# A change to a kernel

A Trainium2 kernel in raw Bass. Each change is traced through the code before it is run; then its result is given, and at the end why.

## The inputs

From the reference program:

~~~python
kernel_name = 'mk_gnn_preln_d2_gnn_r32_ea6f09'
~~~

The reference program's inputs, by name, type and shape:

~~~text
x: float32 [128, 768]
src: int32 [2048]
dst: int32 [2048]
edge_attr_256: float32 [2048, 256]
L0_gnn_Wn: float32 [768, 768]
L0_gnn_bn: float32 [768]
L0_gnn_We: float32 [768, 256]
L0_gnn_be: float32 [768]
L0_gnn_W1: float32 [3, 768, 1536]
L0_gnn_b1: float32 [3, 768]
L0_gnn_ln_g: float32 [3, 768]
L0_gnn_ln_b: float32 [3, 768]
L0_gnn_W2: float32 [3, 768, 768]
L0_gnn_b2: float32 [3, 768]
L0_gnn_Wqkv: float32 [2304, 768]
L0_gnn_bqkv: float32 [2304]
L0_gnn_Wo: float32 [768, 768]
L0_gnn_bo: float32 [768]
L1_gnn_W: float32 [64, 64]
L1_gnn_attn_l: float32 [1, 12, 64]
L1_gnn_attn_r: float32 [1, 12, 64]
L1_gnn_W_res: float32 [64, 64]
~~~

## The kernel

This version passes the check below. Parts that the changes do not touch are left out, as marked.

~~~python
from contextlib import ExitStack
import concourse.bass as bass
from concourse import mybir
ALU = mybir.AluOpType
# ... lines 5 to 10 stand in the diff
D = 768
DE = 256
E = 2048
L = 3
C = D // 128
HC = C // 2
HF = D // 2
ET = E // 128
NH0, DH0 = 8, 96
NH1, DH1 = 12, 64
QG = HF // DH0
ZG = 4
NG = NH1 // ZG
EPS = 1e-5
# ... lines 25 to 40 stand in the diff
            return ctx.enter_context(nc.sbuf_tensor(name, shape, dt))
        def sem(name):
            return ctx.enter_context(nc.semaphore(name))
        banks = [ctx.enter_context(nc.psum_tensor(f"bank{i}", [128, 512], F32)) for i in range(8)]
        ring = sb("ring", [128, SLOTS, GU, HF])
        we_sb = sb("we_sb", [128, DE // 128, D])
        wo_slot = GROUPS % SLOTS
        wo_slots = -(-NH0 * D // (GU * HF))
# ... lines 49 to 55 stand in the diff
            for s in shape[1:]:
                size *= s
            words = size if dt == F32 else (size + 1) // 2
            flat = shared[0:shape[0], taken[when]:taken[when] + words]
            taken[when] += words
            if dt != F32:
                flat = flat.bitcast(dt)[:, 0:size]
            if len(shape) == 3:
                return flat.rearrange("p (a b) -> p a b", a=shape[1])
            if len(shape) == 4:
# ... lines 66 to 97 stand in the diff
        rstd = sb("rstd", [128, 1])
# ... lines 99 to 106 stand in the diff
        kT = sb("kT", [DH0, 2, QG, 128])
        top = sb("top", [128, 2, QG])
        ntop = sb("ntop", [128, 2, QG])
        probs = share("late", [128, 2, QG, 128])
# ... lines 111 to 119 stand in the diff
        vlr = sb("vlr", [128, C * 2 * NH1])
        a_parts = sb("a_parts", [96, 128], BF16)
        a_mid = sb("a_mid", [2 * NH1, 128], BF16)
# ... lines 123 to 145 stand in the diff
        bias_split = sem("bias_split")
        ef_psum, count_psum, vlr_psum = sem("ef_psum"), sem("count_psum"), sem("vlr_psum")
        ef_ready, count_ready, vlr_ready = sem("ef_ready"), sem("count_ready"), sem("vlr_ready")
        wbd_zero = sem("wbd_zero")
        edge_psum, edge_ready = sem("edge_psum"), sem("edge_ready")
# ... lines 151 to 158 stand in the diff
        score_psum, top_ready, exp_ready = sem("score_psum"), sem("top_ready"), sem("exp_ready")
        probs_ready, probsT_psum, probsT_ready = sem("probs_ready"), sem("probsT_psum"), sem("probsT_ready")
        attn_psum, attn_ready = sem("attn_psum"), sem("attn_ready")
        o_psum = sem("o_psum")
        a_psum, a_ready = sem("a_psum"), sem("a_ready")
        ft_psum, ft_ready, res_ready = sem("ft_psum"), sem("ft_ready"), sem("res_ready")
# ... lines 165 to 195 stand in the diff
                sp.wait_ge(y_ready, g + 1)
                cs = slice(g * ZG * DH1, (g + 1) * ZG * DH1)
                sp.dma_start(out[:, cs], y[:, cs]).then_inc(stored, 16)
            sp.wait_ge(stored, 16 * NG)
        @block.gpsimd
        def _(pool):
# ... lines 202 to 222 stand in the diff
                    pool.wait_ge(pool_c, n)
                    nc.gpsimd.affine_select(out=t[:], in_=t[:], compare_op=ALU.not_equal, fill=1.0,
                                            base=-32 * part - off, pattern=[[-1, NH1], [0, 128]],
                                            channel_multiplier=1).then_inc(pool_c, 1)
# ... lines 227 to 256 stand in the diff
            def xhat_turn(n):
                for c in range(C):
                    if c % HC == 0:
                        pe.wait_ge(xhat_ready, 2 * n + c // HC + 1)
                    mm = pe.transpose(banks[4 + c // HC][:, c % HC * 128:(c % HC + 1) * 128],
                                      xhat[:, c * 128:(c + 1) * 128], ident[:])
                    if c % HC == HC - 1:
                        mm.then_inc(xhatT_psum, 1)
            def nodes_turn(ver, half):
                pe.wait_ge(nodes_ready, 2 * ver + half + 1)
                for c in range(half * HC, (half + 1) * HC):
# ... lines 268 to 349 stand in the diff
                    pe.wait_ge(qkT_ready, i - 1)
                for h in range(QG):
                    mm = pe.transpose(banks[4 + i % 2][0:DH0, h * 128:(h + 1) * 128],
# ... lines 353 to 366 left out
            def attend(g):
# ... lines 368 to 372 left out
                mm.then_inc(attn_psum, 1)
            def project_out(half, g):
# ... lines 375 to 407 stand in the diff
                pe.wait_ge(hT_ready, C * (1 + L) + c + 1)
                mm = pe.matmul(banks[0][0:2 * NH1, 0:128], vlr[:, c * 2 * NH1:(c + 1) * 2 * NH1], hT[:, c, :],
                               start=c == 0, stop=c == C - 1)
            mm.then_inc(a_psum, 1)
# ... lines 412 to 414 left out
            for c in range(C):
                o = banks[1 + c // 2][:, c % 2 * 256:c % 2 * 256 + 256]
# ... lines 417 to 423 stand in the diff
                bank = banks[zb[g]]
                hs = slice(g * ZG, (g + 1) * ZG)
# ... lines 426 to 428 left out
                for h in range(ZG):
                    mm = pe.matmul(bank[:, h * 128:(h + 1) * 128], sel_l[:, g * ZG + h, :], a_parts[:],
# ... lines 431 to 461 stand in the diff
                    rs = slice(half * DH1, (half + 1) * DH1)
                    act.dma_start(wbd[rs, t, rs], gat_wt[t]).then_inc(in_wbd, 16)
# ... lines 464 to 466 left out
            def turned_relu(n, l=None):
                for c in range(C):
                    if c % HC == 0:
                        act.wait_ge(xhatT_psum, 2 * n + c // HC + 1)
                    src = banks[4 + c // HC][:, c % HC * 128:(c % HC + 1) * 128]
# ... lines 472 to 502 stand in the diff
            def exps(g):
                act.wait_ge(top_ready, g + 1)
                for h in range(QG):
                    ins = nc.scalar.activation(probs[:, g, h, :], banks[6 + g][:, h * 128:(h + 1) * 128], ACT.Exp,
                                               bias=ntop[:, g, h:h + 1], scale=SCALE,
                                               accum_out=psum_[:, g, h:h + 1])
                ins.then_inc(exp_ready, 1)
# ... lines 510 to 522 stand in the diff
            for b in range(NG):
                act.wait_ge(ft_psum, b + 1)
                src = banks[1 + b][:].rearrange("p (c t h o) -> p c t h o", c=2, t=2, h=2)
# ... lines 526 to 534 left out
        def _(dve):
            links = [0]
            def link(ins):
                links[0] += 1
                ins.then_inc(vchain, 1)
# ... lines 540 to 551 stand in the diff
                V.bn_aggr(mv[:], stats[:].rearrange("p a b -> p (a b)")).then_inc(stats_ready, 1)
            def normalise(n, halves):
                dve.wait_ge(std_ready, n + 1)
                link(V.reciprocal(rstd[:], std[:]))
# ... lines 556 to 582 stand in the diff
            for half in range(2):
                rs = slice(half * DH1, (half + 1) * DH1)
                for t in range(2):
# ... lines 586 to 614 stand in the diff
            def qkT_out(i):
                dve.wait_ge(qkT_psum, i + 1)
                V.tensor_copy((qT if i % 2 == 0 else kT)[:, i // 2, :, :],
                              banks[4 + i % 2][0:DH0, :].rearrange("p (h n) -> p h n", h=QG)).then_inc(qkT_ready, 1)
# ... lines 619 to 622 left out
            def divide(g):
                dve.wait_ge(exp_ready, g + 1)
                link(V.reciprocal(prec[:, g, :], psum_[:, g, :]))
                V.tensor_tensor(probs[:, g, :, :], probs[:, g, :, :],
                                prec[:, g, :].unsqueeze(2).to_broadcast([128, QG, 128]), ALU.mult).then_inc(probs_ready, 1)
            def attn_out(g):
# ... lines 629 to 640 stand in the diff
            attn_out(1)
# ... lines 642 to 646 left out
            aggregate_stats()
# ... lines 648 to 654 stand in the diff
            V.tensor_copy(a_parts[32:32 + R, :], a_rest[:])
            link(V.tensor_copy(a_mid[:], a_rest[:]))
            V.tensor_tensor(a_parts[64:64 + R, :], a_rest[:], a_mid[:], ALU.subtract).then_inc(a_ready, 1)
# ... lines 658 to 693 left out
def kernel(**inputs):
    import numpy as np
# ... lines 696 to 710 stand in the diff
        "idx": np.stack([a["src"].reshape(128, ET), a["dst"].reshape(128, ET)], 1),
        "ef": a["edge_attr_256"].reshape(128, ET, DE),
# ... lines 713 to 721 stand in the diff
    }
# ... lines 723 to 729 left out
~~~

## The check

Each version is built for the chip and then run in the instruction-level simulator with its race detector on. The run must end, and the outputs must be finite and agree with the reference within bounds. A version can fail by a data race, a semaphore race, a deadlock, NaN or inf, wrong values, a read of memory that it has not written, or a refusal by the build. The simulator fills memory that was never written with NaN and refuses most reads of bytes that still belong to an earlier tile.

## Change 1, to the kernel above

~~~diff
--- before.py
+++ after.py
@@ -5,6 +5,7 @@
 ACT = mybir.ActivationFunctionType
 AX = mybir.AxisListType
 F32 = mybir.dt.float32
+F32R = mybir.dt.float32r
 BF16 = mybir.dt.bfloat16
 I32 = mybir.dt.int32
 N = 128
@@ -25,16 +26,23 @@
 SCALE = DH0 ** -0.5
 SLOPE = 0.2
 MASKED = -1e30
-GU = 6
+JU = 3
+GU = 2 * JU
 SLOTS = 8
-U_N = 2 * C
-U_1 = 4 * C
-U_L = U_1 + U_N
-GROUPS = (U_N + L * U_L + 6 * C) // GU
-BIAS = {"n": 0, "1": D, "2": D + L * D, "qkv": D + 2 * L * D, "o": 4 * D + 2 * L * D}
+JSLOTS = 4
+G_N = 2
+G_1, G_2 = 4, 2
+G_L = G_1 + G_2
+G_QKV = 6
+GROUPS = G_N + L * G_L + G_QKV
+J_L = 2 * G_1
+JOBS = [(G_N + l * G_L + i // 2, i % 2) for l in range(L) for i in range(J_L)]
+JOBS += [(GROUPS - G_QKV + i // 2, i % 2) for i in range(2 * G_QKV)]
+BIAS = {"n": (0, 0), "1": (0, D), "2": (32, 0), "o": (32, L * D), "qkv": (64, 0)}
+BW = (L + 1) * D
 BT = 5 * D + 2 * L * D
 BR = BT // 128
-def build(nc, x, idx, ef, wstream, we, wo, biases, be, ln_cols, gat_w, gat_wt, gat_attn, out):
+def build(nc, x, idx, ef, wstream, we, wo, biases, cols_in, gat_w, gat_wt, gat_attn, out):
     ctx = ExitStack()
     with ctx:
         def sb(name, shape, dt=F32):
@@ -49,7 +57,7 @@
         assert wo_slot + wo_slots <= SLOTS
         wo_sb = ring[0:DH0].rearrange("p s u f -> p (s u f)")[
             :, wo_slot * GU * HF:wo_slot * GU * HF + NH0 * D].rearrange("p (h f) -> p h f", h=NH0)
-        shared = sb("shared", [128, ET * DE + ET * 128 + ET * 64 + (ET * 129 + 1) // 2])
+        shared = sb("shared", [128, ET * DE + ET * 128 + ET * 64 + ET * 64])
         taken = {"early": 0, "late": 0}
         def share(when, shape, dt=F32):
             size = 1
@@ -66,32 +74,38 @@
                 return flat.rearrange("p (a b c) -> p a b c", a=shape[1], b=shape[2])
             return flat
         ef_sb = share("early", [128, ET, DE])
+        late_at = [(wo_slot + wo_slots) * GU * HF]
+        def late(shape):
+            size = shape[1] * (shape[2] if len(shape) == 3 else 1)
+            flat = ring[0:shape[0]].rearrange("p s u f -> p (s u f)")[:, late_at[0]:late_at[0] + size]
+            late_at[0] += size
+            assert late_at[0] <= SLOTS * GU * HF
+            return flat if len(shape) == 2 else flat.rearrange("p (a b) -> p a b", a=shape[1])
+        w_hi = sb("w_hi", [128, JSLOTS, JU, HF], F32R)
+        w_lo = sb("w_lo", [128, JSLOTS, JU, HF], F32R)
         x_sb = sb("x_sb", [128, D])
         idx_sb = sb("idx_sb", [128, 2, ET], I32)
         idxf = sb("idxf", [128, 2, ET])
-        iota = sb("iota", [128, 128])
+        iota = sb("iota", [128, 128], BF16)
         ident = sb("ident", [128, 128])
         identb = sb("identb", [128, 128], BF16)
-        ones3 = sb("ones3", [3, 128], BF16)
-        onesc = sb("onesc", [128, 1], BF16)
+        ones = sb("ones", [128, 128], BF16)
         eps = sb("eps", [128, 1])
         oh_dst = share("early", [128, ET, 128])
         oh_dstb = share("early", [128, ET, 128], BF16)
-        oh_srcb = share("early", [128, ET, 129], BF16)
+        oh_srcb = share("early", [128, ET, 128], BF16)
         ef_sumT = sb("ef_sumT", [128, DE // 128, 128])
         countT = sb("countT", [128, 128])
-        degree = sb("degree", [128, 1])
+        degree = sb("degree", [128, 128])
         diag = sb("diag", [128, 128])
         mixT = sb("mixT", [128, 128])
         mask = sb("mask", [128, 128], BF16)
-        degree_row = sb("degree_row", [1, 128])
-        be_sb = sb("be_sb", [1, D])
         edgeT = sb("edgeT", [128, C, 128])
-        cols = sb("cols", [128, 2, L * C])
+        cols = sb("cols", [128, 2 * L + 1, C])
         bias_sb = sb("bias_sb", [BR, 128])
         bias_p = sb("bias_p", [BR, 3, 128], BF16)
         bias_r = sb("bias_r", [BR, 2, 128])
-        brow = sb("brow", [3, BT], BF16)
+        brow = sb("brow", [64 + 3, BW], BF16)
         stats = sb("stats", [128, 2, 6])
         mv = sb("mv", [128, 2])
         std = sb("std", [128, 1])
@@ -99,8 +113,11 @@
         xhat = sb("xhat", [128, D])
         hT = sb("hT", [128, C, 128])
         nodes = sb("nodes", [128, D])
-        nodesT = sb("nodesT", [128, C, 128])
-        aggT = sb("aggT", [128, C, 128])
+        nodesT_hi = sb("nodesT_hi", [128, C, 128], F32R)
+        nodesT_lo = sb("nodesT_lo", [128, C, 128], F32R)
+        agg = xhat[:].rearrange("p (c n) -> p c n", c=C)
+        aggT_hi = sb("aggT_hi", [128, C, 128], F32R)
+        aggT_lo = sb("aggT_lo", [128, C, 128], F32R)
         qk = share("late", [128, 4, HF])
         v = share("late", [128, 2, HF])
         qT = sb("qT", [DH0, 2, QG, 128])
@@ -111,9 +128,9 @@
         psum_ = sb("psum_", [128, 2, QG])
         prec = sb("prec", [128, 2, QG])
         probsT = share("late", [128, 2, QG, 128])
-        attnT = sb("attnT", [DH0, NH0, 128])
+        attnT = late([DH0, NH0, 128])
         xn = sb("xn", [128, D])
-        x1 = sb("x1", [128, D])
+        x1 = late([128, D])
         w2x = sb("w2x", [DH1, 128])
         attn_lr = sb("attn_lr", [DH1, 2 * NH1])
         wbd = sb("wbd", [128, 2, 128])
@@ -123,23 +140,24 @@
         a_rest = sb("a_rest", [2 * NH1, 128])
         sel_l = sb("sel_l", [96, NH1, 128], BF16)
         sel_r = sb("sel_r", [96, NH1, 128], BF16)
-        ft = sb("ft", [128, NH1, DH1 + 1])
-        res = sb("res", [128, NH1, DH1])
+        ft = late([128, NH1, DH1 + 1])
+        res = late([128, NH1, DH1])
         zl = share("late", [128, NH1, 128])
         nzm = sb("nzm", [128, NH1])
         w = share("late", [128, NH1, 128])
-        wT = sb("wT", [128, NH1, 128])
+        wT = late([128, NH1, 128])
         den = sb("den", [128, NH1])
         rden = sb("rden", [128, NH1])
-        agg1 = sb("agg1", [128, NH1, DH1])
-        y = sb("y", [128, D])
+        agg1 = late([128, NH1, DH1])
+        y = late([128, D])
         in_x, in_idx, in_we, in_wo, in_small, in_bias, in_brow, in_gat, in_wbd = map(
             sem, ["in_x", "in_idx", "in_we", "in_wo", "in_small", "in_bias", "in_brow", "in_gat", "in_wbd"])
         in_ef = [sem(f"in_ef{i}") for i in range(4)]
         in_slot = [sem(f"in_slot{i}") for i in range(SLOTS)]
-        own_used = sem("own_used")
+        hi_ready, lo_ready, job_used = sem("hi_ready"), sem("lo_ready"), sem("job_used")
         pool_c = sem("pool_c")
         consts = sem("consts")
+        ft_ones = sem("ft_ones")
         sels = sem("sels")
         vchain, achain = sem("vchain"), sem("achain")
         onehot_f, onehot_b = sem("onehot_f"), sem("onehot_b")
@@ -151,8 +169,9 @@
         stats_ready, std_ready, xhat_ready = sem("stats_ready"), sem("std_ready"), sem("xhat_ready")
         xhatT_psum, hT_ready = sem("xhatT_psum"), sem("hT_ready")
         nodes_psum, nodes_ready = sem("nodes_psum"), sem("nodes_ready")
-        nodesT_psum, nodesT_ready = sem("nodesT_psum"), sem("nodesT_ready")
+        nodesT_psum, nodesT_hi_ready, nodesT_lo_ready = sem("nodesT_psum"), sem("nodesT_hi_ready"), sem("nodesT_lo_ready")
         agg_psum, agg_ready = sem("agg_psum"), sem("agg_ready")
+        agg_hi_ready, agg_lo_ready = sem("agg_hi_ready"), sem("agg_lo_ready")
         h1_psum = sem("h1_psum")
         qkv_psum, qkv_ready = sem("qkv_psum"), sem("qkv_ready")
         qkT_psum, qkT_ready = sem("qkT_psum"), sem("qkT_ready")
@@ -165,31 +184,31 @@
         z_psum, zl_ready, nzm_ready, w_ready = sem("z_psum"), sem("zl_ready"), sem("nzm_ready"), sem("w_ready")
         wT_psum, wT_ready = sem("wT_psum"), sem("wT_ready")
         gagg_psum, y_ready, stored = sem("gagg_psum"), sem("y_ready"), sem("stored")
-        def unit(u):
-            return ring[:, u // GU % SLOTS, u % GU, :]
-        assert GU == C
+        def unit(g, i):
+            return ring[:, g % SLOTS, i, :]
         last_use = [(nodes_psum, 1), (nodes_psum, 2)]
         for l in range(L):
-            for half in range(2):
-                last_use += [(own_used, 2 * l + half + 1), (h1_psum, 2 * l + half + 1)]
+            last_use += [(lo_ready, J_L * l + 2 * i + 2) for i in range(G_1)]
             last_use += [(nodes_psum, 2 * l + 3), (nodes_psum, 2 * l + 4)]
-        last_use += [(qkv_psum, i + 1) for i in range(6)]
+        last_use += [(lo_ready, J_L * L + 2 * i + 2) for i in range(G_QKV)]
         def bank3(b, n):
             return banks[b][:, 0:n * 128].rearrange("p (c n) -> p c n", c=n)
         block = ctx.enter_context(nc.Block())
         @block.sync
         def _(sp):
-            sp.dma_start(idx_sb[:], idx).then_inc(in_idx, 16)
-            for i in range(4):
-                sp.dma_start(ef_sb[:, 4 * i:4 * i + 4, :], ef[:, 4 * i:4 * i + 4, :]).then_inc(in_ef[i], 16)
-                if i == 0:
-                    sp.dma_start(x_sb[:], x).then_inc(in_x, 16)
-            for g in range(GROUPS):
+            def load(g):
                 if g >= SLOTS:
                     sp.wait_ge(*last_use[g - SLOTS])
                 sp.dma_start(ring[:, g % SLOTS, :, :], wstream[g]).then_inc(in_slot[g % SLOTS], 16)
-                if g == U_N // GU - 1:
-                    sp.dma_start(we_sb[:], we).then_inc(in_we, 16)
+            sp.dma_start(idx_sb[:], idx).then_inc(in_idx, 16)
+            sp.dma_start(x_sb[:], x).then_inc(in_x, 16)
+            for g in range(G_N + 2):
+                load(g)
+            for i in range(4):
+                sp.dma_start(ef_sb[:, 4 * i:4 * i + 4, :], ef[:, 4 * i:4 * i + 4, :]).then_inc(in_ef[i], 16)
+            sp.dma_start(we_sb[:], we).then_inc(in_we, 16)
+            for g in range(G_N + 2, GROUPS):
+                load(g)
             sp.wait_ge(*last_use[GROUPS - SLOTS + wo_slots - 1])
             sp.dma_start(wo_sb[:], wo).then_inc(in_wo, 16)
             for g in range(NG):
@@ -202,21 +221,18 @@
             nc.gpsimd.iota(iota[:], [[1, 128]], base=0, channel_multiplier=0,
                            allow_small_or_imprecise_dtypes=True).then_inc(consts, 1)
             nc.gpsimd.memset(ident[:], 0.0).then_inc(pool_c, 1)
-            nc.gpsimd.memset(oh_srcb[:, :, 128:129], 1.0).then_inc(consts, 1)
-            nc.gpsimd.memset(ones3[:], 1.0).then_inc(consts, 1)
-            nc.gpsimd.memset(onesc[:], 1.0).then_inc(consts, 1)
+            nc.gpsimd.memset(ones[:], 1.0).then_inc(consts, 1)
             nc.gpsimd.memset(eps[:], EPS).then_inc(consts, 1)
             pool.wait_ge(pool_c, 1)
             nc.gpsimd.affine_select(out=ident[:], in_=ident[:], compare_op=ALU.not_equal, fill=1.0, base=0,
                                     pattern=[[-1, 128]], channel_multiplier=1).then_inc(consts, 1)
             nc.gpsimd.memset(wbd[:], 0.0).then_inc(wbd_zero, 1)
             nc.gpsimd.memset(vlr[:], 0.0).then_inc(wbd_zero, 1)
-            pool.wait_ge(consts, 6)
+            pool.wait_ge(consts, 4)
             nc.gpsimd.tensor_copy(identb[:], ident[:]).then_inc(sels, 1)
             nc.gpsimd.memset(sel_l[:], 0.0).then_inc(pool_c, 1)
             nc.gpsimd.memset(sel_r[:], 0.0).then_inc(pool_c, 1)
             nc.gpsimd.memset(a_parts[:], 0.0).then_inc(sels, 1)
-            nc.gpsimd.memset(ft[:, :, DH1:DH1 + 1], 1.0).then_inc(sels, 1)
             n = 3
             for part in range(3):
                 for t, off in ((sel_l, 0), (sel_r, NH1)):
@@ -227,30 +243,43 @@
                     n += 1
             pool.wait_ge(pool_c, n)
             nc.gpsimd.memset(den[:], 0.0).then_inc(sels, 1)
+            pool.wait_ge(bias_split, 3)
+            for p in range(3):
+                r = 0
+                for q, rows in ((0, (L + 1) * C), (32, (L + 1) * C), (64, L * C)):
+                    pool.dma_start(brow[q + p:q + p + 1, 0:rows * 128].rearrange("o (r n) -> o r n", n=128),
+                                  bias_p[r:r + rows, p, :]).then_inc(in_brow, 16)
+                    r += rows
+            pool.wait_ge(lo_ready, len(JOBS))
+            nc.gpsimd.memset(ft[:, :, DH1:DH1 + 1], 1.0).then_inc(ft_ones, 1)
         @block.tensor
         def _(pe):
-            def weights(u):
-                if u % GU == 0:
-                    g = u // GU
-                    pe.wait_ge(in_slot[g % SLOTS], 16 * (g // SLOTS + 1))
-            def bias(bank, at, stop=False):
-                pe.matmul(bank[:, 0:HF], ones3[:], brow[:, at:at + HF], start=True, stop=stop)
-            pe.wait_ge(consts, 6)
-            for j in range(ET):
-                if j % 4 == 0:
-                    pe.wait_ge(onehot_f, j // 4 + 1)
-                    pe.wait_ge(in_ef[j // 4], 16)
-                for k in range(2):
-                    mm = pe.matmul(banks[k][:, 0:128], ef_sb[:, j, k * 128:(k + 1) * 128], oh_dst[:, j, :],
-                                   start=j == 0, stop=j == ET - 1)
-            mm.then_inc(ef_psum, 1)
+            def landed(g):
+                pe.wait_ge(in_slot[g % SLOTS], 16 * (g // SLOTS + 1))
+            def bias(bank, name, at, stop=False):
+                p, c = BIAS[name]
+                return pe.matmul(bank[:, 0:HF], ones[p:p + 3, :], brow[p:p + 3, c + at:c + at + HF],
+                                 start=False, stop=stop)
+            def products(bank, j, his, los, start, act_lo):
+                js = j % JSLOTS
+                pe.wait_ge(hi_ready, j + 1)
+                for i in range(JU):
+                    pe.matmul(bank[:, 0:HF], his[i], w_hi[:, js, i, :], start=start and i == 0, stop=False)
+                pe.wait_ge(lo_ready, j + 1)
+                for i in range(JU):
+                    pe.matmul(bank[:, 0:HF], his[i], w_lo[:, js, i, :], start=False, stop=False)
+                pe.wait_ge(*act_lo)
+                for i in range(JU):
+                    mm = pe.matmul(bank[:, 0:HF], los[i], w_hi[:, js, i, :], start=False, stop=False)
+                mm.then_inc(job_used, 1)
+            pe.wait_ge(consts, 4)
             pe.wait_ge(onehot_b, 2)
             for j in range(ET):
-                pe.matmul(banks[6][:, 0:128], oh_srcb[:, j, 0:128], oh_dstb[:, j, :], start=j == 0, stop=j == ET - 1)
+                pe.matmul(banks[6][:, 0:128], oh_srcb[:, j, :], oh_dstb[:, j, :], start=j == 0, stop=j == ET - 1)
             for j in range(ET):
-                pe.matmul(banks[7][:, 0:129], oh_dstb[:, j, :], oh_srcb[:, j, :], start=j == 0, stop=j == ET - 1)
+                pe.matmul(banks[7][:, 0:128], oh_dstb[:, j, :], oh_srcb[:, j, :], start=j == 0, stop=j == ET - 1)
             for j in range(ET):
-                mm = pe.matmul(banks[2][0:1, 0:128], onesc[:], oh_dstb[:, j, :], start=j == 0, stop=j == ET - 1)
+                mm = pe.matmul(banks[2][:, 0:128], ones[:], oh_dstb[:, j, :], start=j == 0, stop=j == ET - 1)
             mm.then_inc(count_psum, 1)
             pe.wait_ge(in_gat, 48)
             pe.matmul(banks[3][:, 0:2 * NH1], w2x[:], attn_lr[:], start=True, stop=True).then_inc(vlr_psum, 1)
@@ -268,82 +297,87 @@
                     mm = pe.transpose(banks[4 + half][:, c % HC * 128:(c % HC + 1) * 128],
                                       nodes[:, c * 128:(c + 1) * 128], ident[:])
                 mm.then_inc(nodesT_psum, 1)
-            def nodes_product(ver, u0, at):
+            def nodes_product(ver, g0, name, at):
                 for half in range(2):
                     if ver == 0:
                         pe.wait_ge(count_ready, 4)
                         pe.wait_ge(vlr_ready, 4)
                     bank = banks[2 + half]
-                    bias(bank, at + half * HF)
+                    landed(g0 + half)
                     for k in range(C):
-                        u = u0 + half * C + k
-                        weights(u)
                         pe.wait_ge(hT_ready, C * ver + k + 1)
                         if half == 1 and k == HC:
                             nodes_turn(ver, 0)
-                        mm = pe.matmul(bank[:, 0:HF], hT[:, k, :], unit(u), start=False, stop=k == C - 1)
+                        if k == C - 1:
+                            pe.wait_ge(in_brow, 144)
+                            bias(bank, name, at + half * HF)
+                        mm = pe.matmul(bank[:, 0:HF], hT[:, k, :], unit(g0 + half, k), start=k == 0, stop=k == C - 1)
                     mm.then_inc(nodes_psum, 1)
+            def nodes_job(bank, ver, j, part, start=False):
+                ks = range(part * HC, (part + 1) * HC)
+                pe.wait_ge(nodesT_hi_ready, 2 * ver + part + 1)
+                products(bank, j, [nodesT_hi[:, k, :] for k in ks], [nodesT_lo[:, k, :] for k in ks], start,
+                         (nodesT_lo_ready, 2 * ver + part + 1))
+            def aggregate(l, half):
+                pe.wait_ge(agg_ready, 2 * l)
+                for c in range(half * HC, (half + 1) * HC):
+                    mm = pe.matmul(banks[6 + half][:, c % HC * 128:(c % HC + 1) * 128],
+                                   nodes[:, c * 128:(c + 1) * 128], mixT[:], start=True, stop=True)
+                mm.then_inc(agg_psum, 1)
+            def agg_job(bank, l, j, part):
+                ks = range(part * HC, (part + 1) * HC)
+                pe.wait_ge(agg_hi_ready, 2 * l + part + 1)
+                products(bank, j, [aggT_hi[:, k, :] for k in ks], [aggT_lo[:, k, :] for k in ks], False,
+                         (agg_lo_ready, 2 * l + part + 1))
             xhat_turn(0)
-            pe.wait_ge(in_brow, 48)
-            nodes_product(0, 0, BIAS["n"])
-            pe.wait_ge(in_we, 16)
-            pe.wait_ge(in_small, 32)
-            pe.wait_ge(ef_ready, 1)
-            for c in range(C):
-                o = banks[6 + c // HC][:, c % HC * 128:(c % HC + 1) * 128]
-                cs = slice(c * 128, (c + 1) * 128)
-                pe.matmul(o, we_sb[:, 0, cs], ef_sumT[:, 0, :], start=True, stop=False)
-                pe.matmul(o, we_sb[:, 1, cs], ef_sumT[:, 1, :], start=False, stop=False)
-                mm = pe.matmul(o, be_sb[:, cs], degree_row[:], start=False, stop=True)
-            mm.then_inc(edge_psum, 1)
+            nodes_product(0, 0, "n", 0)
             for l in range(L):
-                u0 = U_N + l * U_L
-                def aggregate(half):
-                    if l == 0:
-                        pe.wait_ge(edge_ready, 1)
-                    else:
-                        pe.wait_ge(agg_ready, 2 * l)
-                    for c in range(half * HC, (half + 1) * HC):
-                        mm = pe.matmul(banks[6 + half][:, c % HC * 128:(c % HC + 1) * 128],
-                                       nodes[:, c * 128:(c + 1) * 128], mixT[:], start=True, stop=True)
-                    mm.then_inc(agg_psum, 1)
-                aggregate(0)
+                j0 = J_L * l
+                h0, h1 = banks[0], banks[1]
+                nodes_job(h0, l, j0, 0, start=True)
+                nodes_turn(l, 1)
+                if l > 0:
+                    aggregate(l, 0)
+                    aggregate(l, 1)
+                nodes_job(h1, l, j0 + 1, 0, start=True)
+                nodes_job(h0, l, j0 + 2, 1)
+                nodes_job(h1, l, j0 + 3, 1)
+                if l == 0:
+                    pe.wait_ge(onehot_f, 1)
+                    for j in range(ET):
+                        if j % 4 == 0:
+                            pe.wait_ge(in_ef[j // 4], 16)
+                        for k in range(2):
+                            mm = pe.matmul(banks[2 + k][:, 0:128], ef_sb[:, j, k * 128:(k + 1) * 128],
+                                           oh_dst[:, j, :], start=j == 0, stop=j == ET - 1)
+                    mm.then_inc(ef_psum, 1)
+                    pe.wait_ge(in_we, 16)
+                    pe.wait_ge(ef_ready, 1)
+                    for c in range(C):
+                        o = banks[6 + c // HC][:, c % HC * 128:(c % HC + 1) * 128]
+                        cs = slice(c * 128, (c + 1) * 128)
+                        pe.matmul(o, we_sb[:, 0, cs], ef_sumT[:, 0, :], start=True, stop=False)
+                        mm = pe.matmul(o, we_sb[:, 1, cs], ef_sumT[:, 1, :], start=False, stop=True)
+                    mm.then_inc(edge_psum, 1)
+                    pe.wait_ge(edge_ready, 1)
+                    aggregate(l, 0)
+                    aggregate(l, 1)
                 for half in range(2):
                     bank = banks[half]
-                    bias(bank, BIAS["1"] + l * D + half * HF)
-                    for k in range(2 * C):
-                        u = u0 + half * 2 * C + k
-                        weights(u)
-                        if half == 0 and k == 0:
-                            pe.wait_ge(nodesT_ready, 2 * l + 1)
-                        if half == 0 and k == HC:
-                            nodes_turn(l, 1)
-                            aggregate(1)
-                            pe.wait_ge(nodesT_ready, 2 * l + 2)
-                        if half == 0 and k == C:
-                            pe.wait_ge(agg_ready, 2 * l + 2)
-                        lhs = nodesT[:, k, :] if k < C else aggT[:, k - C, :]
-                        mm = pe.matmul(bank[:, 0:HF], lhs, unit(u), start=False, stop=k == 2 * C - 1)
-                        if k == C - 1:
-                            mm.then_inc(own_used, 1)
-                    mm.then_inc(h1_psum, 1)
+                    agg_job(bank, l, j0 + 4 + 2 * half, 0)
+                    agg_job(bank, l, j0 + 5 + 2 * half, 1)
+                    bias(bank, "1", l * D + half * HF, stop=True).then_inc(h1_psum, 1)
                 xhat_turn(1 + l)
-                nodes_product(1 + l, u0 + U_1, BIAS["2"] + l * D)
-            u0 = U_N + L * U_L
-            def project(i, bank, at):
-                if i >= 4:
+                nodes_product(1 + l, G_N + l * G_L + G_1, "2", l * D)
+            j0 = J_L * L
+            qkv_banks = [banks[i] for i in (0, 1, 2, 3, 0, 1)]
+            def project(i, part, job):
+                if i >= 4 and part == 0:
                     pe.wait_ge(qkv_ready, i - 3)
-                bias(bank, BIAS["qkv"] + at)
-                for k in range(C):
-                    u = u0 + i * C + k
-                    weights(u)
-                    if i == 0 and k == 0:
-                        pe.wait_ge(nodesT_ready, 2 * L + 1)
-                    if i == 0 and k == HC:
-                        nodes_turn(L, 1)
-                        pe.wait_ge(nodesT_ready, 2 * L + 2)
-                    mm = pe.matmul(bank[:, 0:HF], nodesT[:, k, :], unit(u), start=False, stop=k == C - 1)
-                mm.then_inc(qkv_psum, 1)
+                nodes_job(qkv_banks[i], L, j0 + job, part, start=part == 0)
+                if part == 1:
+                    at = [0, D, HF, D + HF, 2 * D, 2 * D + HF][i]
+                    bias(qkv_banks[i], "qkv", at, stop=True).then_inc(qkv_psum, 1)
             def turn_qk(i):
                 pe.wait_ge(qkv_ready, i + 1)
                 if i >= 2:
@@ -375,33 +409,41 @@
                 bank = banks[6 + half]
                 if g == 0:
                     pe.wait_ge(exp_ready, half + 1)
-                    bias(bank, BIAS["o"] + half * HF)
                 pe.wait_ge(attn_ready, g + 1)
                 for h in range(g * QG, (g + 1) * QG):
                     mm = pe.matmul(bank[:, 0:HF], attnT[:, h, :], wo_sb[:, h, half * HF:(half + 1) * HF],
-                                   start=False, stop=h == NH0 - 1)
+                                   start=h == 0, stop=h == NH0 - 1)
+                    if h == 0:
+                        bias(bank, "o", half * HF)
                 if g == 1:
                     mm.then_inc(o_psum, 1)
-            project(0, banks[0], 0)
-            project(1, banks[1], D)
+            project(0, 0, 0)
+            nodes_turn(L, 1)
+            project(1, 0, 1)
+            project(0, 1, 2)
+            project(1, 1, 3)
+            project(2, 0, 4)
             turn_qk(0)
-            project(2, banks[2], HF)
             turn_qk(1)
-            project(3, banks[3], D + HF)
+            project(2, 1, 5)
             scores(0)
+            project(3, 0, 6)
+            project(3, 1, 7)
+            project(4, 0, 8)
             turn_qk(2)
-            project(4, banks[0], 2 * D)
             turn_qk(3)
+            project(4, 1, 9)
             scores(1)
-            project(5, banks[1], 2 * D + HF)
             turn_probs(0)
+            project(5, 0, 10)
+            project(5, 1, 11)
             attend(0)
             pe.wait_ge(in_wo, 16)
             project_out(0, 0)
+            project_out(1, 0)
             turn_probs(1)
             attend(1)
             project_out(0, 1)
-            project_out(1, 0)
             project_out(1, 1)
             xhat_turn(1 + L)
             for c in range(C):
@@ -417,7 +459,7 @@
                 mm = pe.matmul(o, hT[:, c, :], wbd[:], start=True, stop=True)
                 if c % 2 == 1:
                     mm.then_inc(ft_psum, 1)
-            pe.wait_ge(sels, 4)
+            pe.wait_ge(sels, 3)
             pe.wait_ge(a_ready, 1)
             zb = [6, 7, 0]
             for g in range(NG):
@@ -431,31 +473,34 @@
                                    start=False, stop=h == ZG - 1)
                 mm.then_inc(z_psum, 1)
             tb = [4, 5, 6]
-            for g in range(NG):
+            def turn_weights(g):
                 pe.wait_ge(w_ready, ZG * (g + 1))
                 for h in range(ZG):
                     mm = pe.transpose(banks[tb[g]][:, h * 128:(h + 1) * 128], w[:, g * ZG + h, :], ident[:])
                 mm.then_inc(wT_psum, 1)
+            def gather(g):
                 pe.wait_ge(wT_ready, g + 1)
                 pe.wait_ge(ft_ready, NG)
+                pe.wait_ge(ft_ones, 1)
                 pe.wait_ge(res_ready, NG)
                 for h in range(ZG):
                     hh = g * ZG + h
                     mm = pe.matmul(banks[1 + g][:, h * (DH1 + 1):(h + 1) * (DH1 + 1)], wT[:, hh, :], ft[:, hh, :],
                                    start=True, stop=True)
                 mm.then_inc(gagg_psum, 1)
+            turn_weights(0)
+            turn_weights(1)
+            gather(0)
+            turn_weights(2)
+            gather(1)
+            gather(2)
         @block.scalar
         def _(act):
             act.dma_start(bias_sb[:], biases).then_inc(in_bias, 16)
-            act.dma_start(cols[:], ln_cols).then_inc(in_small, 16)
-            act.dma_start(be_sb[:], be).then_inc(in_small, 16)
+            act.dma_start(cols[:], cols_in).then_inc(in_small, 16)
             act.dma_start(w2x[:, 0:DH1], gat_w).then_inc(in_gat, 16)
             act.dma_start(w2x[:, DH1:128], gat_w).then_inc(in_gat, 16)
             act.dma_start(attn_lr[:], gat_attn).then_inc(in_gat, 16)
-            act.wait_ge(bias_split, 3)
-            for p in range(3):
-                act.dma_start(brow[p:p + 1, :].rearrange("o (r n) -> o r n", n=128),
-                              bias_p[:, p, :]).then_inc(in_brow, 16)
             act.wait_ge(wbd_zero, 1)
             for half in range(2):
                 for t in range(2):
@@ -472,31 +517,53 @@
                     if l is None:
                         nc.scalar.activation(hT[:, c, :], src, ACT.Relu).then_inc(hT_ready, 1)
                     else:
-                        i = l * C + c
-                        nc.scalar.activation(hT[:, c, :], src, ACT.Relu, scale=cols[:, 0, i:i + 1],
-                                             bias=cols[:, 1, i:i + 1]).then_inc(hT_ready, 1)
-            def nodesT_out(ver, half):
+                        nc.scalar.activation(hT[:, c, :], src, ACT.Relu, scale=cols[:, l, c:c + 1],
+                                             bias=cols[:, L + l, c:c + 1]).then_inc(hT_ready, 1)
+            def nodesT_high(ver, half):
                 act.wait_ge(nodesT_psum, 2 * ver + half + 1)
-                nc.scalar.copy(nodesT[:, half * HC:(half + 1) * HC, :], bank3(4 + half, HC)).then_inc(nodesT_ready, 1)
-            act.wait_ge(consts, 6)
+                nc.scalar.copy(nodesT_hi[:, half * HC:(half + 1) * HC, :],
+                               bank3(4 + half, HC)).then_inc(nodesT_hi_ready, 1)
+            def agg_high(l, half):
+                act.wait_ge(agg_ready, 2 * l + half + 1)
+                cs = slice(half * HC, (half + 1) * HC)
+                nc.scalar.copy(aggT_hi[:, cs, :], agg[:, cs, :]).then_inc(agg_hi_ready, 1)
+            def high(j):
+                g, part = JOBS[j]
+                act.wait_ge(in_slot[g % SLOTS], 16 * (g // SLOTS + 1))
+                if j >= JSLOTS:
+                    act.wait_ge(job_used, j - JSLOTS + 1)
+                nc.scalar.copy(w_hi[:, j % JSLOTS, :, :],
+                               ring[:, g % SLOTS, part * JU:(part + 1) * JU, :]).then_inc(hi_ready, 1)
+            act.wait_ge(consts, 4)
             std_of(0)
             turned_relu(0)
+            act.wait_ge(onehot_b, 2)
+            nc.scalar.copy(oh_dst[:], oh_dstb[:]).then_inc(onehot_f, 1)
+            nodesT_high(0, 0)
+            high(0)
+            nodesT_high(0, 1)
+            for j in (1, 2, 3, 4, 5):
+                high(j)
             act.wait_ge(ef_psum, 1)
             for k in range(2):
-                ins = nc.scalar.copy(ef_sumT[:, k, :], banks[k][:, 0:128])
+                ins = nc.scalar.copy(ef_sumT[:, k, :], banks[2 + k][:, 0:128])
             ins.then_inc(ef_ready, 1)
-            nodesT_out(0, 0)
-            act.wait_ge(edge_psum, 1)
-            for half in range(2):
-                ins = nc.scalar.copy(edgeT[:, half * HC:(half + 1) * HC, :], bank3(6 + half, HC))
-            ins.then_inc(edge_ready, 1)
-            act.wait_ge(in_small, 32)
+            act.wait_ge(in_small, 16)
             for l in range(L):
-                nodesT_out(l, 1)
+                j0 = J_L * l
+                if l > 0:
+                    nodesT_high(l, 1)
+                    high(j0 + 4)
+                agg_high(l, 0)
+                agg_high(l, 1)
+                for j in range(j0 + 5 + (l == 0), j0 + 10):
+                    high(j)
                 std_of(1 + l)
                 turned_relu(1 + l, l)
-                nodesT_out(1 + l, 0)
-            nodesT_out(L, 1)
+                high(j0 + 10)
+                nodesT_high(1 + l, 0)
+                high(j0 + 11)
+            nodesT_high(L, 1)
             def qkv_out(i, dst):
                 act.wait_ge(qkv_psum, i + 1)
                 nc.scalar.copy(dst, banks[[0, 1, 2, 3, 0, 1][i]][:, 0:HF]).then_inc(qkv_ready, 1)
@@ -510,13 +577,24 @@
             def probsT_out(g):
                 act.wait_ge(probsT_psum, g + 1)
                 nc.scalar.copy(probsT[:, g, :, :], bank3(4 + g, QG)).then_inc(probsT_ready, 1)
-            for i in range(4):
-                qkv_out(i, qk[:, i, :])
+            j0 = J_L * L
+            high(j0 + 4)
+            high(j0 + 5)
+            qkv_out(0, qk[:, 0, :])
+            qkv_out(1, qk[:, 1, :])
+            high(j0 + 6)
+            high(j0 + 7)
+            qkv_out(2, qk[:, 2, :])
+            high(j0 + 8)
             exps(0)
+            high(j0 + 9)
+            qkv_out(3, qk[:, 3, :])
+            high(j0 + 10)
             qkv_out(4, v[:, 0, :])
+            high(j0 + 11)
+            probsT_out(0)
             exps(1)
             qkv_out(5, v[:, 1, :])
-            probsT_out(0)
             probsT_out(1)
             std_of(1 + L)
             turned_relu(1 + L)
@@ -540,12 +618,10 @@
                 dve.wait_ge(vchain, links[0])
             V = nc.vector
             dve.wait_ge(in_idx, 16)
-            dve.wait_ge(consts, 6)
+            dve.wait_ge(consts, 4)
             link(V.tensor_copy(idxf[:], idx_sb[:]))
             for j in range(ET):
-                ins = V.tensor_scalar(oh_dst[:, j, :], iota[:], idxf[:, 1, j:j + 1], None, ALU.is_equal)
-                if j % 4 == 3:
-                    ins.then_inc(onehot_f, 1)
+                V.tensor_scalar(oh_srcb[:, j, :], iota[:], idxf[:, 0, j:j + 1], None, ALU.is_equal)
             def stats_half(half, src):
                 return V.bn_stats(stats[:, half, :], src)
             def aggregate_stats():
@@ -556,27 +632,25 @@
                 for half in range(2):
                     V.tensor_scalar(xhat[:, half * HF:(half + 1) * HF], halves[half], mv[:, 0:1], rstd[:, 0:1],
                                     ALU.subtract, ALU.mult).then_inc(xhat_ready, 1)
+            dve.wait_ge(in_x, 16)
+            link(stats_half(0, x_sb[:, 0:HF]))
+            link(stats_half(1, x_sb[:, HF:D]))
+            aggregate_stats()
+            for j in range(ET):
+                ins = V.tensor_scalar(oh_dstb[:, j, :], iota[:], idxf[:, 1, j:j + 1], None, ALU.is_equal)
+            ins.then_inc(onehot_b, 2)
+            normalise(0, [x_sb[:, 0:HF], x_sb[:, HF:D]])
             dve.wait_ge(in_bias, 16)
             link(V.tensor_copy(bias_p[:, 0, :], bias_sb[:]))
             link(V.tensor_tensor(bias_r[:, 0, :], bias_sb[:], bias_p[:, 0, :], ALU.subtract))
             link(V.tensor_copy(bias_p[:, 1, :], bias_r[:, 0, :]))
             V.tensor_tensor(bias_p[:, 2, :], bias_r[:, 0, :], bias_p[:, 1, :], ALU.subtract).then_inc(bias_split, 3)
-            dve.wait_ge(in_x, 16)
-            link(stats_half(0, x_sb[:, 0:HF]))
-            link(stats_half(1, x_sb[:, HF:D]))
-            aggregate_stats()
-            for j in range(ET):
-                V.tensor_scalar(oh_srcb[:, j, 0:128], iota[:], idxf[:, 0, j:j + 1], None, ALU.is_equal)
-            normalise(0, [x_sb[:, 0:HF], x_sb[:, HF:D]])
-            V.tensor_copy(oh_dstb[:, 0:8, :], oh_dst[:, 0:8, :]).then_inc(onehot_b, 1)
-            V.tensor_copy(oh_dstb[:, 8:16, :], oh_dst[:, 8:16, :]).then_inc(onehot_b, 1)
             dve.wait_ge(count_psum, 1)
             V.tensor_copy(countT[:], banks[6][:, 0:128]).then_inc(count_ready, 1)
-            link(V.tensor_copy(degree[:], banks[7][:, 128:129]))
+            V.tensor_copy(degree[:], banks[2][:, 0:128]).then_inc(count_ready, 1)
             V.tensor_scalar(mask[:], banks[7][:, 0:128], 0.0, MASKED, ALU.is_equal, ALU.mult).then_inc(count_ready, 1)
-            V.tensor_copy(degree_row[:], banks[2][0:1, 0:128]).then_inc(count_ready, 1)
-            link(V.tensor_scalar(diag[:], ident[:], degree[:, 0:1], None, ALU.mult))
-            dve.wait_ge(count_ready, 1)
+            dve.wait_ge(count_ready, 2)
+            link(V.tensor_tensor(diag[:], ident[:], degree[:], ALU.mult))
             V.tensor_tensor(mixT[:], diag[:], countT[:], ALU.add).then_inc(count_ready, 1)
             dve.wait_ge(vlr_psum, 1)
             dve.wait_ge(wbd_zero, 2)
@@ -586,29 +660,74 @@
                     o = half + NH1 * t
                     V.tensor_copy(vlr[rs, o:o + (C - 1) * 26 + 1:26],
                                   banks[3][rs, o:o + 11:2]).then_inc(vlr_ready, 1)
-            def nodes_out(ver):
-                for half in range(2):
-                    hs = slice(half * HF, (half + 1) * HF)
-                    dve.wait_ge(nodes_psum, 2 * ver + half + 1)
-                    if ver == 0:
-                        V.tensor_copy(nodes[:, hs], banks[2 + half][:, 0:HF]).then_inc(nodes_ready, 1)
-                    else:
-                        V.tensor_tensor(nodes[:, hs], banks[2 + half][:, 0:HF], nodes[:, hs],
-                                        ALU.add).then_inc(nodes_ready, 1)
-            nodes_out(0)
+            def nodes_out(ver, half):
+                hs = slice(half * HF, (half + 1) * HF)
+                dve.wait_ge(nodes_psum, 2 * ver + half + 1)
+                if ver == 0:
+                    V.tensor_copy(nodes[:, hs], banks[2 + half][:, 0:HF]).then_inc(nodes_ready, 1)
+                else:
+                    V.tensor_tensor(nodes[:, hs], banks[2 + half][:, 0:HF], nodes[:, hs],
+                                    ALU.add).then_inc(nodes_ready, 1)
+            def nodesT_low(ver, half):
+                dve.wait_ge(nodesT_hi_ready, 2 * ver + half + 1)
+                cs = slice(half * HC, (half + 1) * HC)
+                V.tensor_tensor(nodesT_lo[:, cs, :], bank3(4 + half, HC), nodesT_hi[:, cs, :].bitcast(F32),
+                                ALU.subtract).then_inc(nodesT_lo_ready, 1)
+            def agg_sum(l, half):
+                dve.wait_ge(agg_psum, 2 * l + half + 1)
+                cs = slice(half * HC, (half + 1) * HC)
+                V.tensor_tensor(agg[:, cs, :], bank3(6 + half, HC), edgeT[:, cs, :], ALU.add).then_inc(agg_ready, 1)
+            def agg_low(l, half):
+                dve.wait_ge(agg_hi_ready, 2 * l + half + 1)
+                cs = slice(half * HC, (half + 1) * HC)
+                V.tensor_tensor(aggT_lo[:, cs, :], agg[:, cs, :], aggT_hi[:, cs, :].bitcast(F32),
+                                ALU.subtract).then_inc(agg_lo_ready, 1)
+            def low(j):
+                g, part = JOBS[j]
+                dve.wait_ge(hi_ready, j + 1)
+                V.tensor_tensor(w_lo[:, j % JSLOTS, :, :], ring[:, g % SLOTS, part * JU:(part + 1) * JU, :],
+                                w_hi[:, j % JSLOTS, :, :].bitcast(F32), ALU.subtract).then_inc(lo_ready, 1)
+            nodes_out(0, 0)
+            nodesT_low(0, 0)
+            nodes_out(0, 1)
+            low(0)
+            nodesT_low(0, 1)
+            for j in (1, 2, 3, 4, 5):
+                low(j)
+            dve.wait_ge(edge_psum, 1)
+            dve.wait_ge(in_small, 16)
+            for c in range(C):
+                ins = V.scalar_tensor_tensor(out=edgeT[:, c, :], in0=degree[:], scalar=cols[:, 2 * L, c:c + 1],
+                                             in1=banks[6 + c // HC][:, c % HC * 128:(c % HC + 1) * 128],
+                                             op0=ALU.mult, op1=ALU.add)
+            ins.then_inc(edge_ready, 1)
             dve.wait_ge(edge_ready, 1)
             for l in range(L):
-                for half in range(2):
-                    dve.wait_ge(agg_psum, 2 * l + half + 1)
-                    cs = slice(half * HC, (half + 1) * HC)
-                    V.tensor_tensor(aggT[:, cs, :], bank3(6 + half, HC), edgeT[:, cs, :],
-                                    ALU.add).then_inc(agg_ready, 1)
-                for half in range(2):
-                    dve.wait_ge(h1_psum, 2 * l + half + 1)
-                    link(stats_half(half, banks[half][:, 0:HF]))
+                j0 = J_L * l
+                if l > 0:
+                    nodesT_low(l, 1)
+                agg_sum(l, 0)
+                agg_sum(l, 1)
+                agg_low(l, 0)
+                agg_low(l, 1)
+                for j in range(j0 + 4 + 2 * (l == 0), j0 + 8):
+                    low(j)
+                dve.wait_ge(h1_psum, 2 * l + 1)
+                link(stats_half(0, banks[0][:, 0:HF]))
+                low(j0 + 8)
+                dve.wait_ge(h1_psum, 2 * l + 2)
+                link(stats_half(1, banks[1][:, 0:HF]))
                 aggregate_stats()
                 normalise(1 + l, [banks[0][:, 0:HF], banks[1][:, 0:HF]])
-                nodes_out(1 + l)
+                low(j0 + 9)
+                low(j0 + 10)
+                nodes_out(1 + l, 0)
+                nodesT_low(1 + l, 0)
+                low(j0 + 11)
+                nodes_out(1 + l, 1)
+            nodesT_low(L, 1)
+            j0 = J_L * L
+            low(j0 + 4)
             dve.wait_ge(nodes_ready, 2 * (L + 1))
             V.tensor_tensor(xn[:], nodes[:], x_sb[:], ALU.add).then_inc(vchain, 1)
             links[0] += 1
@@ -629,12 +748,19 @@
                 dve.wait_ge(attn_psum, g + 1)
                 V.tensor_copy(attnT[:, g * QG:(g + 1) * QG, :],
                               banks[2 + g][0:DH0, :].rearrange("p (h n) -> p h n", h=QG)).then_inc(attn_ready, 1)
+            low(j0 + 5)
             qkT_out(0)
             qkT_out(1)
+            low(j0 + 6)
+            low(j0 + 7)
             tops(0)
+            low(j0 + 8)
+            low(j0 + 9)
+            divide(0)
             qkT_out(2)
-            divide(0)
             qkT_out(3)
+            low(j0 + 10)
+            low(j0 + 11)
             tops(1)
             divide(1)
             attn_out(0)
@@ -648,7 +774,7 @@
             normalise(1 + L, [x1[:, 0:HF], x1[:, HF:D]])
             R = 2 * NH1
             dve.wait_ge(a_psum, 1)
-            dve.wait_ge(sels, 4)
+            dve.wait_ge(sels, 3)
             a_bank = banks[0][0:R, 0:128]
             link(V.tensor_copy(a_parts[0:R, :], a_bank))
             link(V.tensor_tensor(a_rest[:], a_bank, a_parts[0:R, :], ALU.subtract))
@@ -696,15 +822,18 @@
     import concourse.bacc as bacc
     from concourse.bass_utils import run_bass_kernel_spmd as run
     a = {k: np.asarray(v) for k, v in inputs.items()}
-    def units(wt):
-        i, o = wt.shape
-        return wt.reshape(i // 128, 128, o // HF, HF).transpose(2, 0, 1, 3).reshape(-1, 128, HF)
+    def units(w):
+        o, i = w.shape
+        return w.T.reshape(i // 128, 128, o // HF, HF).transpose(2, 0, 1, 3)
     pre = "L0_gnn_"
-    stream = [units(a[pre + "Wn"].T)]
+    flat = lambda u: u.reshape(-1, 128, HF)
+    stream = [flat(units(a[pre + "Wn"]))]
     for l in range(L):
-        stream += [units(a[pre + "W1"][l].T), units(a[pre + "W2"][l].T)]
-    wqkv = units(a[pre + "Wqkv"].T).reshape(6, C, 128, HF)
-    stream += [wqkv[[0, 2, 1, 3, 4, 5]].reshape(-1, 128, HF)]
+        u = units(a[pre + "W1"][l])
+        stream += [u[0, 0:HC], u[1, 0:HC], u[0, HC:C], u[1, HC:C], u[0, C:], u[1, C:]]
+        stream += [flat(units(a[pre + "W2"][l]))]
+    q0, q1, k0, k1, v0, v1 = units(a[pre + "Wqkv"])
+    stream += [q0[0:HC], k0[0:HC], q0[HC:C], k0[HC:C], q1, k1, v0, v1]
     stream = np.concatenate(stream)
     arrays = {
         "x": a["x"],
@@ -713,9 +842,8 @@
         "wstream": stream.reshape(GROUPS, GU, 128, HF).transpose(0, 2, 1, 3),
         "we": a[pre + "We"].T.reshape(DE // 128, 128, D).transpose(1, 0, 2),
         "wo": a[pre + "Wo"].T.reshape(NH0, DH0, D).transpose(1, 0, 2),
-        "biases": np.concatenate([a[pre + n].reshape(-1) for n in ("bn", "b1", "b2", "bqkv", "bo")]).reshape(BR, 128),
-        "be": a[pre + "be"].reshape(1, D),
-        "ln_cols": np.stack([a[pre + n].reshape(L * C, 128).T for n in ("ln_g", "ln_b")], 1),
+        "biases": np.concatenate([a[pre + n].reshape(-1) for n in ("bn", "b1", "b2", "bo", "bqkv")]).reshape(BR, 128),
+        "cols_in": np.concatenate([a[pre + n].reshape(-1, C, 128) for n in ("ln_g", "ln_b", "be")]).transpose(2, 0, 1),
         "gat_w": a["L1_gnn_W"],
         "gat_wt": np.stack([a["L1_gnn_W"].T, a["L1_gnn_W_res"].T]),
         "gat_attn": np.concatenate([a["L1_gnn_attn_l"][0].T, a["L1_gnn_attn_r"][0].T], 1),
~~~

### Trace

1. The diff in order.
- Constants: adds `F32R`; `GU = 2 * JU` stays 6; adds `JSLOTS`, `JOBS`, `G_*`, `BW`; `BIAS` becomes (partition, column) pairs.
- Buffers: `late()` carves attnT, x1, ft, res, wT, agg1 and y out of `ring`; adds w_hi, w_lo, nodesT_hi/lo and aggT_hi/lo; `agg` aliases xhat; degree is now a row broadcast; brow sits at partitions 0, 32 and 64.
- Semaphores: hi_ready, lo_ready, job_used, ft_ones and the hi/lo ready pairs are added; own_used goes.
- `last_use`: W1 and QKV groups are freed by `lo_ready`, Wn and W2 groups by `nodes_psum`.
- Sync: load order is changed; the wo load keeps its wait expression.
- Pool: 4 consts; nine brow DMAs; ft ones memset late.
- PE: three-product jobs, counts first, ef sums in layer 0, banks 2/3 for ef.
- ACT and DVE: `high(j)`, `low(j)`, agg splits, new one-hot order.
- Host: stream order matches the jobs; biases and cols_in are reordered.

2. Space in `ring`. `GROUPS` = 2 + 3·6 + 6 = 26, `wo_slot` = 26 % 8 = 2, and `wo_slots` = ceil(6144 / 2304) = 3. So `late_at` starts at 5·2304 = 11520 of 18432 words. The takers are 1024 + 768 + 780 + 768 + 1536 + 768 + 768 = 6412, ending at 17932, so the assert holds. They lie in slots 5 to 7, whose last groups are 21, 22 and 23. DVE issues `low(j0 + 11)` before `attn_out(0)`, and Pool waits `lo_ready` 36 before the ft ones. ACT writes ft and res only after `ft_psum`, far behind that. These tenants are covered, since `attn_out(0)` waits `attn_psum`, which PE signals only after it has waited `lo_ready` 36 for job 35.

3. Do the job semaphores run dry? PE takes jobs 0..35 in rising order, and `high(j)` waits `job_used` j − 3. In layer 0, highs 0..3 go free, and 4 and 5 need jobs 0 and 1, which precede the ef sums. Lows 6 and 7 come before `h1_psum` 1, and PE needs lo 5..8 for jobs 4..7. `high(j0 + 10)` needs job j0 + 6, done before the relu. In QKV, `high(j0 + 9)` stands behind `exps(0)`, which needs `tops(0)`, which needs only lows 6 and 7 ahead of it; PE job 9 comes after those scores. No cycle appears in the printed order.

4. Is `agg` over xhat safe? `agg_sum(l, 0)` waits `agg_psum`, whose matmuls follow `xhat_turn(l)` on PE, and matmuls complete in program order by the Trainium skill's TensorE page. `normalise(1 + l)` rewrites it after `agg_low` waited for ACT's `agg_hi_ready`. That alias is ordered.

5. Banks 0 and 1. The next layer's job j0 starts bank 0 after `xhat_turn(1 + l)`, which waits `xhat_ready`, given when DVE has read banks 0 and 1. Closed.

6. Operands. The hi/lo products have F32R on both sides; bias matmuls use bf16 `ones[p:p + 3]` and `brow[p:p + 3]` at the same start 0, 32 or 64. `brow` gets nine DMAs, and `in_brow` 144 is their full total, so no partial count is taken. The BIAS columns match the host order bn, b1 | b2, bo | bqkv, with row counts 24, 24 and 18, total 66 = BR.

7. Slot release for loads. The list is: 0–1 nodes; layer 0 at 2–5 lo and 6–7 nodes; layer 1 at 8–11 lo and 12–13 nodes; layer 2 at 14–17 lo and 18–19 `nodes_psum` 7 and 8; 20–25 lo. `load(8)` waits entry 0, `load(16)` waits entry 8 (`lo_ready` 10), and `load(25)` waits entry 17, `(lo_ready, 24)`. A low follows its high through `hi_ready`, so both ring readers are done. The loads are right.

8. The wo load. It covers slots 2, 3 and part of 4 on partitions 0..95, which held groups 18, 19 and 20. Its wait is `sp.wait_ge(*last_use[GROUPS - SLOTS + wo_slots - 1])`, which is entry 26 − 8 + 3 − 1 = 20, now `(lo_ready, 24 + 0 + 2)` = 26. Before the change entry 20 was a `qkv_psum` count, signalled by PE after all its nodes products. Does `lo_ready` 26 also imply that groups 18 and 19 are read?

9. Groups 18 and 19 are W2 of layer 2, read straight from the ring by PE in `nodes_product(3, 18, "2", ...)` through `unit(g0 + half, k)`. Their release is `nodes_psum` 7 and 8. The largest nodes count Sync has waited for is entry 13, `nodes_psum` 6.

10. When does `lo_ready` reach 26? It is the completion of `low(25)`. In layer 2 `j0` = 16, and DVE runs `normalise(3, ...)`, `low(j0 + 9)` (job 25), `low(j0 + 10)`, and only then `nodes_out(3, 0)`, whose `dve.wait_ge(nodes_psum, 7)` is the first look at that product. `low(25)` needs `hi_ready` 26; ACT runs `high(25)` before `std_of(3)`, with `job_used` 22. So it is ready by the time DVE reaches it.

11. PE at that point: `xhat_turn(3)` needs `xhat_ready`, then `nodes_product` needs `hT_ready` from six ACT relus, then twelve 384-column fp32 matmuls. DVE needs only one 1152-element subtract to finish `low(25)`. Sync then has nothing but `load(25)`'s wait for `lo_ready` 24 behind it, and issues `sp.dma_start(wo_sb[:], wo)`. Nothing on Sync's path includes `nodes_psum` 7 or 8.

12. Does DMA queueing close it? Groups 24 and 25 may still be in flight, but the Trainium skill says that DMAs on one queue are not ordered in completion and that only a semaphore gives order. Even a delay would be timing, not an edge. Slots 2 and 3 are therefore written by the DMA while PE reads the same bytes for k = 0..5 of both halves. Slot 4, group 20, is itself free, as jobs 24 and 25 were split.

13. Remaining places. Host order q0,k0,q0,k0,q1,k1,v0,v1 fits `project(i, part, job)`. In `project_out` the start flag falls on h == 0 for each bank, with the bias added next. The attend and scores lines are partly left out and no verdict rests on them.

14. Weighing: steps 8 to 11 give one unordered pair, the wo DMA write against PE's reads of ring slots 2 and 3, present on every schedule as a missing edge. Wrong W2 weights could follow, but the race is what the detector should meet first. Nothing earlier in the program was found to stop it. The forecast is a data race.

Verdict before the run: it fails with a data race (chance of passing: 4 in 100).

### Result

The version failed with a data race.

~~~text
RaceCondition: Single-core race (core 0)
WRITE(ring) without proper synchronization with prior op READ(ring) which is PE instruction #418, but this WRITE is only synchronized with PE instructions through #411. The current op is SDMA packets on HWDGE queue of SP (qSPDynamicHW) engines 0,1,2,3,4,5,6,7,8,9,10,11,12,13,14,15 (#33 on engine 0).
Prior Instruction I-767 :  PE Matmult wait:S[hT_ready]>=19 out=[dt.float32@bank2_set:[[512, 128], [1, 384]]] in=[dt.float32@ring_set+4608:[[18432, 128], [1, 384]], dt.float32@hT_set:[[768, 128], [1, 128]]] start_tensor_calc=True stop_tensor_calc=False tile_size=(128, 128) tile_position=(0, 0) 
Current Instruction I-104 :  SP DMACopy wait:S[lo_ready]>=26 out=[dt.float32@ring_set+4608:[[18432, 96], [1, 6144]]] in=[dt.float32@wo_set:[[6144, 96], [1, 6144]]] queue=qSPDynamicHW mode=Copy oob_is_err=True cce_op=AluOpType.bypass single_packet=False ant_dge_precooked=True  update:S[in_wo]+=16
~~~

## Trying a fix

Steps 8 to 11 found it: the `SP DMACopy` waiting `S[lo_ready]>=26` overwrites `ring_set+4608`, slot 2, unordered with PE #418, a W2 read. The load must await every group it replaces, 18 to 20, so a loop over their `last_use` entries adds `nodes_psum` 7 and 8.

~~~diff
--- before.py
+++ after.py
@@ -210,5 +210,6 @@
             for g in range(G_N + 2, GROUPS):
                 load(g)
-            sp.wait_ge(*last_use[GROUPS - SLOTS + wo_slots - 1])
+            for g in range(GROUPS - SLOTS, GROUPS - SLOTS + wo_slots):
+                sp.wait_ge(*last_use[g])
             sp.dma_start(wo_sb[:], wo).then_inc(in_wo, 16)
             for g in range(NG):
~~~

`nodes_psum` 8 completes after the last W2 read of slots 2 and 3, and `lo_ready` 26 still covers both readers of slot 4. Neither count depends on `in_wo`, so the added waits make no cycle, and all stream loads are issued before them. Space is unchanged. The remaining risk is a second fault in the attention or GAT phase, where some lines are left out; the printed orders there show none. Chance of passing: 90 in 100.

The patched version passed the check.

The pass confirms the wait loop in the simulator; the patched version was not run on a chip. The patch cures the fault by supplying the missing release. `nodes_psum` 7 is already implied by 8, so that wait is harmless surplus. What it gives up is the `wo_sb` load starting during the last W2 product, the overlap that was unsafe. The printed code shows no other load behind one wait for several slots.

## Why change 1 failed

The rule rests on the Trainium skill's DMA page: the DMA engines do not wait on semaphores, and any wait is made by the issuing sequencer before dispatch. A load over several slots is therefore safe only if it is ordered after the engines' reads of every slot by waits or explicit drains, directly or through other waits. In the passing kernel the same expression gave `qkv_psum` 1, which PE signals after all its nodes products, and one count covered all three slots. A chip could load Wo words as W2 weights and give wrong values; not run.

The trace in hindsight. The forecast was right. Steps 8 to 11 decided it, and they hold.

Step 3 is false in "which needs only lows 6 and 7 ahead of it". Ahead of `tops(0)` DVE also runs `low(j0 + 4)`, `low(j0 + 5)`, `qkT_out(0)` and `qkT_out(1)`. The two `qkT_out` calls need PE's turns, and the scores follow job j0 + 5. That job's high is issued before `exps(0)`, so no cycle results.

The body of `tops` is left out, so that step leans partly on unseen lines. The patched version's pass settles the doubts on deadlock, the ring tenants and the `agg` alias for the simulator only.

To carry over. When the releases of ring slots move from one engine's semaphore to several, recheck each DMA that spans several slots behind one wait: a count from the last slot's reader covers the others only if it is ordered after their reads, by that engine's own order or by a chain of waits.
